# Routing rank matmuls moved to float32r: the `before`, `ones` and `hot` operands, their staging and their ordering

A Trainium2 kernel in raw Bass, reviewed for correctness before it was run.

## The reference

~~~python
import numpy as np
import jax
import jax.numpy as jnp
def _softmax(x, axis=-1):
    return jax.nn.softmax(x, axis=axis)
def _gelu(x):
    return jax.nn.gelu(x, approximate=True)
def _silu(x):
    return jax.nn.silu(x)
def _sigmoid(x):
    return jax.nn.sigmoid(x)
def _layernorm(x, axis=-1, eps=1e-05):
    m = jnp.mean(x, axis=axis, keepdims=True)
    v = jnp.var(x, axis=axis, keepdims=True)
    return (x - m) / jnp.sqrt(v + eps)
def _scatter_add(tgt, idx, src, axis=0):
    return tgt.at[idx].add(src)
def _segment_sum(src, seg, n):
    return jax.ops.segment_sum(src, seg, n)
kernel_name = 'mk_seq_postln_d1_jaxref_r8_bedf1a'
def setup_inputs(seed: int=0):
    np.random.seed(seed)
    _w = jnp.asarray
    def _L0_attn_setup():
        import jax, jax.numpy as jnp
        import numpy as np
        HIDDEN = 256
        HEADS = 8
        HEAD_DIM = HIDDEN // HEADS
        EPS = 1e-05
        def _position_thetas(head_dim, scale=10000.0):
            x = jnp.linspace(0.0, 1.0, head_dim // 2)
            thetas = 1.0 / scale ** x
            return jnp.repeat(thetas, 2)
        def _decay_gammas(num_heads):
            x = jnp.linspace(np.log(1 / 32), np.log(1 / 64), num_heads)
            return 1.0 - jnp.exp(x)
        def _decay_mask(n, s, gammas):
            qpos = jnp.arange(n, dtype=jnp.float32)[:, None]
            kpos = jnp.arange(s, dtype=jnp.float32)[None, :]
            dist = qpos - kpos
            dist = jnp.where(dist < 0, jnp.inf, dist)
            return gammas[:, None, None] ** dist[None]
        def _multiply_by_i(x):
            xe = x[..., ::2]
            xo = x[..., 1::2]
            return jnp.stack((-xo, xe), axis=-1).reshape(x.shape)
        def _theta_shift(x, sin, cos):
            return x * cos + _multiply_by_i(x) * sin
        key = jax.random.key(seed)
        ks = jax.random.split(key, 10)
        std = 0.02
        x = jax.random.normal(ks[0], (2, 512, HIDDEN), dtype=jnp.float32)
        def lin(k):
            return jax.random.normal(k, (HIDDEN, HIDDEN), dtype=jnp.float32) * std
        return {'x': x, 'w_q': lin(ks[1]), 'b_q': jnp.zeros((HIDDEN,), jnp.float32), 'w_k': lin(ks[2]), 'b_k': jnp.zeros((HIDDEN,), jnp.float32), 'w_v': lin(ks[3]), 'b_v': jnp.zeros((HIDDEN,), jnp.float32), 'w_g': lin(ks[4]), 'b_g': jnp.zeros((HIDDEN,), jnp.float32), 'w_o': lin(ks[5]), 'b_o': jnp.zeros((HIDDEN,), jnp.float32), 'gn_weight': jnp.ones((HIDDEN,), jnp.float32), 'gn_bias': jnp.zeros((HIDDEN,), jnp.float32)}
    _L0_attn_in = _L0_attn_setup()
    def _L0_ffn_setup():
        import jax, jax.numpy as jnp
        import numpy as np
        E, H, I = (8, 256, 512)
        TOP_K = 1
        B, S = (1, 256)
        key = jax.random.key(seed)
        ks = jax.random.split(key, 7)
        std = 0.02
        return {'hidden_states': jax.random.normal(ks[0], (B, S, H), dtype=jnp.float32), 'router_w': jax.random.normal(ks[1], (E, H), dtype=jnp.float32) * std, 'gate_up_proj': jax.random.normal(ks[2], (E, H, 2 * I), dtype=jnp.float32) * std, 'down_proj': jax.random.normal(ks[3], (E, I, H), dtype=jnp.float32) * std, 'shared_gate_w': jax.random.normal(ks[4], (H, I), dtype=jnp.float32) * std, 'shared_up_w': jax.random.normal(ks[5], (H, I), dtype=jnp.float32) * std, 'shared_down_w': jax.random.normal(ks[6], (I, H), dtype=jnp.float32) * std}
    _L0_ffn_in = _L0_ffn_setup()
    _d = {'L0_attn_x': _L0_attn_in['x'], 'L0_attn_w_q': _L0_attn_in['w_q'], 'L0_attn_b_q': _L0_attn_in['b_q'], 'L0_attn_w_k': _L0_attn_in['w_k'], 'L0_attn_b_k': _L0_attn_in['b_k'], 'L0_attn_w_v': _L0_attn_in['w_v'], 'L0_attn_b_v': _L0_attn_in['b_v'], 'L0_attn_w_g': _L0_attn_in['w_g'], 'L0_attn_b_g': _L0_attn_in['b_g'], 'L0_attn_w_o': _L0_attn_in['w_o'], 'L0_attn_b_o': _L0_attn_in['b_o'], 'L0_attn_gn_weight': _L0_attn_in['gn_weight'], 'L0_attn_gn_bias': _L0_attn_in['gn_bias'], 'L0_ffn_router_w': _L0_ffn_in['router_w'], 'L0_ffn_gate_up_proj': _L0_ffn_in['gate_up_proj'], 'L0_ffn_down_proj': _L0_ffn_in['down_proj'], 'L0_ffn_shared_gate_w': _L0_ffn_in['shared_gate_w'], 'L0_ffn_shared_up_w': _L0_ffn_in['shared_up_w'], 'L0_ffn_shared_down_w': _L0_ffn_in['shared_down_w']}
    _x0 = _d['L0_attn_x']
    _d['L0_attn_x'] = jax.random.normal(jax.random.fold_in(jax.random.key(seed), 1), (16, 256, 256), dtype=_x0.dtype)
    del _x0
    return _d
def reference(L0_attn_x, L0_attn_w_q, L0_attn_b_q, L0_attn_w_k, L0_attn_b_k, L0_attn_w_v, L0_attn_b_v, L0_attn_w_g, L0_attn_b_g, L0_attn_w_o, L0_attn_b_o, L0_attn_gn_weight, L0_attn_gn_bias, L0_ffn_router_w, L0_ffn_gate_up_proj, L0_ffn_down_proj, L0_ffn_shared_gate_w, L0_ffn_shared_up_w, L0_ffn_shared_down_w):
    def _L0_attn_ref(x, w_q, b_q, w_k, b_k, w_v, b_v, w_g, b_g, w_o, b_o, gn_weight, gn_bias):
        import jax, jax.numpy as jnp
        import numpy as np
        HIDDEN = 256
        HEADS = 8
        HEAD_DIM = HIDDEN // HEADS
        EPS = 1e-05
        def _position_thetas(head_dim, scale=10000.0):
            x = jnp.linspace(0.0, 1.0, head_dim // 2)
            thetas = 1.0 / scale ** x
            return jnp.repeat(thetas, 2)
        def _decay_gammas(num_heads):
            x = jnp.linspace(np.log(1 / 32), np.log(1 / 64), num_heads)
            return 1.0 - jnp.exp(x)
        def _decay_mask(n, s, gammas):
            qpos = jnp.arange(n, dtype=jnp.float32)[:, None]
            kpos = jnp.arange(s, dtype=jnp.float32)[None, :]
            dist = qpos - kpos
            dist = jnp.where(dist < 0, jnp.inf, dist)
            return gammas[:, None, None] ** dist[None]
        def _multiply_by_i(x):
            xe = x[..., ::2]
            xo = x[..., 1::2]
            return jnp.stack((-xo, xe), axis=-1).reshape(x.shape)
        def _theta_shift(x, sin, cos):
            return x * cos + _multiply_by_i(x) * sin
        B, N, _ = x.shape
        q = x @ w_q + b_q
        k = x @ w_k + b_k
        v = x @ w_v + b_v
        g = x @ w_g + b_g
        def split(t):
            return t.reshape(B, N, HEADS, HEAD_DIM).transpose(0, 2, 1, 3)
        q, k, v = (split(q), split(k), split(v))
        thetas = _position_thetas(HEAD_DIM)
        pos = jnp.arange(N, dtype=jnp.float32)[:, None] * thetas[None, :]
        sin = jnp.sin(pos)[None, None]
        cos = jnp.cos(pos)[None, None]
        q = _theta_shift(q, sin, cos)
        k = _theta_shift(k, sin, cos)
        gammas = _decay_gammas(HEADS)
        mask = _decay_mask(N, N, gammas)
        scale = HEAD_DIM ** 0.5
        sim = jnp.einsum('bhnd,bhsd->bhns', q, k / scale) * mask[None]
        ret = jnp.einsum('bhns,bhsd->bhnd', sim, v)
        ret = ret.transpose(0, 2, 1, 3).reshape(B, N, HIDDEN)
        r = ret.reshape(B, N, HEADS, HEAD_DIM)
        mean = r.mean(axis=-1, keepdims=True)
        var = r.var(axis=-1, keepdims=True)
        r = (r - mean) / jnp.sqrt(var + EPS)
        ret = r.reshape(B, N, HIDDEN) * gn_weight + gn_bias
        gate = jax.nn.silu(g) * ret
        return gate @ w_o + b_o
    def _L0_ffn_ref(hidden_states, router_w, gate_up_proj, down_proj, shared_gate_w, shared_up_w, shared_down_w):
        import jax, jax.numpy as jnp
        import numpy as np
        E, H, I = (8, 256, 512)
        TOP_K = 1
        B, S = (1, 256)
        orig_shape = hidden_states.shape
        x = hidden_states.reshape(-1, H)
        T = x.shape[0]
        logits = x @ router_w.T
        top_vals, top_idx = jax.lax.top_k(logits, TOP_K)
        scores = jnp.full_like(logits, -jnp.inf)
        scores = scores.at[jnp.arange(T)[:, None], top_idx].set(top_vals)
        scores = jax.nn.sigmoid(scores.astype(jnp.float32)).astype(logits.dtype)
        xr = x[None, :, :] * scores.T[:, :, None]
        gate_up = jnp.einsum('eth,ehf->etf', xr, gate_up_proj)
        gate, up = jnp.split(gate_up, 2, axis=-1)
        routed = jnp.einsum('etf,efh->eth', up * jax.nn.silu(gate), down_proj)
        routed_sum = routed.sum(axis=0)
        shared = jax.nn.silu(x @ shared_gate_w) * (x @ shared_up_w) @ shared_down_w
        return (shared + routed_sum).reshape(orig_shape)
    x = L0_attn_x
    x = _layernorm(x + _L0_attn_ref(x, L0_attn_w_q, L0_attn_b_q, L0_attn_w_k, L0_attn_b_k, L0_attn_w_v, L0_attn_b_v, L0_attn_w_g, L0_attn_b_g, L0_attn_w_o, L0_attn_b_o, L0_attn_gn_weight, L0_attn_gn_bias), axis=-1)
    x = _layernorm(x + _L0_ffn_ref(x, L0_ffn_router_w, L0_ffn_gate_up_proj, L0_ffn_down_proj, L0_ffn_shared_gate_w, L0_ffn_shared_up_w, L0_ffn_shared_down_w), axis=-1)
    return x
_drawn_inputs = setup_inputs
def setup_inputs(seed=0):
    import zlib
    import numpy as np
    out = dict(_drawn_inputs(seed))
    spreads = {'L0_attn_b_q': (0.0, 0.409),
     'L0_attn_b_k': (0.0, 0.1),
     'L0_attn_b_v': (0.0, 0.1),
     'L0_attn_b_g': (0.0, 0.441),
     'L0_attn_b_o': (0.0, 0.1),
     'L0_attn_gn_weight': (1.0, 0.6),
     'L0_attn_gn_bias': (0.0, 0.8)}
    factors = {'L0_ffn_router_w': 6.642,
     'L0_ffn_gate_up_proj': 6.261,
     'L0_ffn_down_proj': 6.254,
     'L0_ffn_shared_gate_w': 8.0,
     'L0_ffn_shared_up_w': 8.0,
     'L0_ffn_shared_down_w': 8.0}
    for name, (base, spread) in spreads.items():
        noise = np.random.default_rng([zlib.crc32(name.encode()), seed]).standard_normal(out[name].shape)
        drawn = base * np.exp(spread * noise) if base else spread * noise
        out[name] = jnp.asarray(drawn.astype(out[name].dtype))
    for name, factor in factors.items():
        out[name] = (out[name] * factor).astype(out[name].dtype)
    return out
~~~

## The kernel before

This version passed the check below.

Parts that the change does not touch are left out, as marked.

~~~python
from contextlib import ExitStack
import numpy as np
import concourse.bass as bass
from concourse import mybir
F32 = mybir.dt.float32
F32R = mybir.dt.float32r
I32 = mybir.dt.int32
ALU = mybir.AluOpType
ACT = mybir.ActivationFunctionType
X = mybir.AxisListType.X
P = 128
SEQS, SEQ, D = 16, 256, 256
HEADS = 8
HD = D // HEADS
HALF = HD // 2
PAIRS = SEQS // 2
TOK = 2 * SEQ
TILES = TOK // P
NTILE = SEQS * SEQ // P
KT = D // P
EXPERTS, FF = 8, 512
FT = FF // P
SLOTS = NTILE + EXPERTS - 1
TOKENS = SEQS * SEQ
EARLY = NTILE - TILES - (EXPERTS - 1)
ROWS = 5
BLANKS = 7
OUTS = 4
TURNS = 8
SEATS = (EXPERTS - 1) * TOKENS + SLOTS * P
SEAT = 3
EPS = 1e-5
N_IN = 8
ROUTE = 13
PASSES = ((0, 0), (0, 1), (1, 0))
def build(nc, x, w_q, b_q, w_k, b_k, w_v, b_v, w_g, b_g, w_o, b_o, gn_w, gn_b, router_w,
          gate_up, down, sh_gate, sh_up, sh_down, x_t, rotation, squares, token_seats, free_seats, out):
    ctx = ExitStack()
    with ctx:
        def scratch(name, shape, dt=F32):
            return nc.dram_tensor(name, shape, dt, kind="Internal").ap()
        def f32(ap):
            return ap.bitcast(F32)
        def tensors(stack):
            return lambda name, shape, dt=F32: stack.enter_context(nc.sbuf_tensor(name, shape, dt))
        xz_d = scratch("xz_d", [TOKENS + 1, 2 * D])
        seat_d = scratch("seat_d", [SEATS, SEAT], I32)
        sb = tensors(ctx)
        ident = sb("ident", [P, P])
        causal = sb("causal", [P, P])
        before = sb("before", [P, P])
        ones = sb("ones", [P, P])
        priority = sb("priority", [P, EXPERTS])
        slot_no = sb("slot_no", [P, SLOTS])
        warm = sb("warm", [P, 1])
        minus_half = sb("minus_half", [P, TILES * HEADS])
        bias_qk = sb("bias_qk", [P, 2, 2])
        bias_v = sb("bias_v", [P, D])
        bias_g = sb("bias_g", [P, KT])
        bias_o = sb("bias_o", [P, D])
        norm_w = sb("norm_w", [P, KT])
        norm_b = sb("norm_b", [P, KT])
        wr = sb("wr", [P, KT, 2, EXPERTS], F32R)
        raw_r = sb("raw_r", [P, KT, EXPERTS])
        mean_v = sb("mean_v", [P, KT, HEADS])
        mean_b = sb("mean_b", [P, HEADS])
        wo = sb("wo", [P, KT, D])
        wsd = sb("wsd", [P, FT, D])
        with ExitStack() as gates:
            gateT = tensors(gates)("gateT", [P, 2, KT, TOK])
# ... lines 71 to 74 left out
        slots_f = sb("slots_f", [P, EXPERTS])
        slot_end = sb("slot_end", [P, EXPERTS])
        skip = sb("skip", [P, EXPERTS])
        early_end = sb("early_end", [P, EXPERTS])
        early_n = sb("early_n", [P, EXPERTS])
        passed = sb("passed", [P, EARLY, EXPERTS - 1])
        skipped = sb("skipped", [P, EARLY, EXPERTS - 1])
        slot_e = sb("slot_e", [P, SLOTS])
        slot_ei = sb("slot_ei", [P, SLOTS], I32)
        slot_r = sb("slot_r", [P, SLOTS])
        slot_row = sb("slot_row", [P, SLOTS])
        slot_ri = sb("slot_ri", [P, SLOTS], I32)
        rest = sb("rest", [P, 2 * TOK - 2 * EARLY * (EXPERTS - 1) - 5 * SLOTS - 8 * EXPERTS])
        seats = sb("seats", [P, NTILE, SEAT], I32)
        stage = sb("stage", [P, TILES, SEAT], I32)
        place_i = sb("place_i", [P, TILES], I32)
        logits = sb("logits", [P, TILES, EXPERTS])
        top = sb("top", [P, TILES])
        hot = sb("hot", [P, TILES, EXPERTS])
        ranked = sb("ranked", [P, TILES, EXPERTS])
        first_of = sb("first_of", [P, TILES])
        start = sb("start", [P, TILES + 1, EXPERTS])
        spot = sb("spot", [P, TILES, EXPERTS])
        place = sb("place", [P, TILES])
        minus_one = sb("minus_one", [P, TILES])
        inv_e = sb("inv_e", [P, TILES])
        powed = sb("powed", [P, TILES])
        powed1 = sb("powed1", [P, TILES])
        zero = sb("zero", [P, EXPERTS])
        region = sb("region", [P, EXPERTS])
        seat = sb("seat", [P, SLOTS, SEAT], I32)
        x1T = sb("x1T", [P, 2, KT, TOK], F32R)
        x1 = sb("x1", [P, TILES, D])
        places = ExitStack()
        with places:
            p_sb = tensors(places)
            wsgu = p_sb("wsgu", [P, 2, 2, KT, FF], F32R)
# ... lines 112 to 177 left out
        duo = [ctx.enter_context(nc.psum_tensor(f"duo{i}", [P, 2, 512], F32)) for i in range(4)]
# ... lines 179 to 198 left out
        def new(name):
            return ctx.enter_context(nc.semaphore(name))
        class sig:
# ... lines 202 to 205 left out
            c_in = new("c_in")
            r_in = new("r_in")
            wqk_in = new("wqk_in")
            wv_in = new("wv_in")
# ... lines 210 to 259 left out
            gu_ps = new("gu_ps")
            sact_ok = new("sact_ok")
            h_ok = new("h_ok")
            h_top = new("h_top")
            h_rest = new("h_rest")
            wsd_hi = new("wsd_hi")
            wsd_lo = new("wsd_lo")
            lgT_ps = new("lgT_ps")
            lgT_ok = new("lgT_ok")
            lg_ps = new("lg_ps")
            lg_ok = new("lg_ok")
            dn_ps = new("dn_ps")
            zs_ok = new("zs_ok")
            zs_out = new("zs_out")
            zero_ok = new("zero_ok")
            zrow_out = new("zrow_out")
            free_out = new("free_out")
            route = new("route")
            hot_ok = new("hot_ok")
            rank_ps = new("rank_ps")
            place_ok = new("place_ok")
            pow_ok = new("pow_ok")
            pow1_ok = new("pow1_ok")
            score_ok = new("score_ok")
            ids_ok = new("ids_ok")
            scat = new("scat")
            plan = new("plan")
            plan_ok = new("plan_ok")
            egu_in = [new(f"egu_in{e}") for e in range(EXPERTS)]
            edn_in = new("edn_in")
            ew_hi = new("ew_hi")
            ew_lo = new("ew_lo")
            ew_lo2 = new("ew_lo2")
            xsT_ps = new("xsT_ps")
            xsT_hi = new("xsT_hi")
            xsT_lo = new("xsT_lo")
            eg_ps = new("eg_ps")
# ... lines 297 to 314 left out
        def x1_of(p):
            return x1_last if p == PAIRS - 1 else x1
        def in_parts(a):
            return 1 <= a < PAIRS - 1
# ... lines 319 to 332 left out
        def spread(vector, n=D):
            return bass.AP(vector.tensor, 0, [[0, P], [1, n]])
        def over(ap, n):
            return bass.AP(ap.tensor, ap.offset, [list(ap.ap[0]), [0, n], *[list(a) for a in ap.ap[1:]]])
        def each(ap, n):
# ... lines 338 to 340 left out
        def _(sp):
# ... lines 342 to 351 left out
            rot_part(2)
            rot_part(3)
            sp.dma_start(bias_g[:, :], b_g.rearrange("(p k) -> p k", k=KT)).then_inc(sig.bias_g_in, 16)
            sp.wait_ge(sig.xT_lo, KT)
            sp.dma_start(x_in[:, :, :], x_t[1].rearrange("p (k n) -> p k n", k=KT)).then_inc(sig.xin, 16)
            sp.wait_ge(sig.rot_in[3], 16)
            sp.wait_ge(sig.wg_in, 16)
            sp.dma_start(raw_gu[:, 0, :, :], sh_gate.rearrange("(k p) n -> p k n", p=P)).then_inc(sig.raw_in, 16)
            sp.dma_start(raw_gu[:, 1, :, :], sh_up.rearrange("(k p) n -> p k n", p=P)).then_inc(sig.raw_in, 16)
            sp.dma_start(raw_r[:, :, :], router_w.rearrange("p (k e) -> p k e", k=KT)).then_inc(sig.raw_in, 16)
            sp.dma_start(ident[:, :], squares[:, 0:P]).then_inc(sig.ident_in, 16)
            sp.dma_start(causal[:, :], squares[:, P:2 * P]).then_inc(sig.ident_in, 16)
            sp.dma_start(wo[:, :, :], w_o.rearrange("(k p) n -> p k n", p=P)).then_inc(sig.c_in, 16)
            sp.dma_start(bias_o[:, :], spread(b_o)).then_inc(sig.c_in, 16)
            sp.dma_start(norm_w[:, :], gn_w.rearrange("(p k) -> p k", k=KT)).then_inc(sig.c_in, 16)
            sp.dma_start(norm_b[:, :], gn_b.rearrange("(p k) -> p k", k=KT)).then_inc(sig.c_in, 16)
            sp.dma_start(x_res[:, :, :], tile_rows(x, 0, TILES)).then_inc(sig.xres_in, 16)
            sp.dma_start(wsd[:, :, :], sh_down.rearrange("(k p) n -> p k n", p=P)).then_inc(sig.r_in, 16)
            sp.dma_start(before[:, :], squares[:, 2 * P:3 * P]).then_inc(sig.r_in, 16)
            sp.dma_start(ones[:, :], squares[:, 3 * P:4 * P]).then_inc(sig.r_in, 16)
            sp.dma_start(priority[:, :], squares[:, 4 * P:4 * P + EXPERTS]).then_inc(sig.r_in, 16)
            sp.dma_start(slot_no[:, :], squares[:, 4 * P + EXPERTS:4 * P + EXPERTS + SLOTS]).then_inc(sig.r_in, 16)
            o = 4 * P + EXPERTS + SLOTS
            sp.dma_start(region[:, :], squares[:, o:o + EXPERTS]).then_inc(sig.r_in, 16)
            sp.dma_start(start[:, TILES, :], squares[:, o:o + EXPERTS]).then_inc(sig.r_in, 16)
            sp.dma_start(seats[:, :, :], token_seats.rearrange("p (t c) -> p t c", c=SEAT)).then_inc(sig.r_in, 16)
            sp.dma_start(seat_d, free_seats).then_inc(sig.free_out, 16)
            def gate_up_in(e):
                sp.dma_start(w_gu[:, e, :, :], gate_up[e].rearrange("(k p) n -> p k n", p=P))\
                    .then_inc(sig.egu_in[e], 16)
            gate_up_in(EXPERTS - 2)
            def step(t):
                if t and has(t + 1):
                    sp.wait_ge(sig.xT_lo, KT * (t + 1))
                    sp.dma_start(x_in[:, :, :], x_t[t + 1].rearrange("p (k n) -> p k n", k=KT)).then_inc(sig.xin, 16)
                if has(t - 2):
                    sp.wait_ge(sig.x1_ok, TILES * (t - 1))
                    if has(t - 1):
# ... lines 390 to 439 left out
        def _(act):
# ... lines 441 to 448 left out
            def x_hi(t):
                for k in range(KT):
                    act.wait_ge(sig.xin, 16 * (t + 1))
                    if t > 1:
                        act.wait_ge(sig.g_ps, KT * (t if t > 2 else t - 1))
                        act.wait_ge(sig.qk_ps, 4 * (t if t > 2 else t - 1))
                    nc.scalar.activation(xT_of(t)[:, 0, k, :], x_in[:, k, :], ACT.Copy).then_inc(sig.xT_hi, 1)
            x_hi(0)
            act.wait_ge(sig.wqk_in, 16 * 2)
            for g in range(2):
                cols = slice(P * g, P * (g + 1))
                nc.scalar.activation(wqk[:, :, 0, :, cols], raw_qk[:, :, :, cols], ACT.Copy).then_inc(sig.w_hi, 1)
            act.wait_ge(sig.center, 4)
            nc.scalar.activation(wvg[:, 0, :, 0:D], raw_vg[:, :, 0:D], ACT.Copy).then_inc(sig.w_hi, 1)
            act.wait_ge(sig.wg_in, 16)
            nc.scalar.activation(wvg[:, 0, :, D:2 * D], raw_vg[:, :, D:2 * D], ACT.Copy).then_inc(sig.w_hi, 1)
            def off_diagonal(a, j):
                act.wait_ge(sig.s_ps, 8 * a + j + 1)
                act.wait_ge(sig.av_ps, at(4 * a + j // 2 - 1))
                nc.scalar.activation(sims[:, j % 4, :, 1, :], sim_duo(a, j)[:, :, P:2 * P], ACT.Copy)\
                    .then_inc(sig.s_off, 1)
            def ret_copy(a, g):
                act.wait_ge(sig.av_ps, 4 * a + 2 * g + 2)
                act.wait_ge(sig.var_ok, 2 * a)
                nc.scalar.activation(retT[:, g, :], duo[2][:, g, :], ACT.Copy).then_inc(sig.retT_ok, 1)
            def squared(a):
                for i in range(2):
# ... lines 476 to 478 left out
            def x1_hi(f):
                for k in range(KT):
# ... lines 481 to 483 left out
                    if f == 0:
                        act.wait_ge(sig.g_ps, KT * 2)
                        act.wait_ge(sig.qk_ps, 4 * 2)
                    nc.scalar.activation(x1T[:, 0, k, :], x1T_duo(f)[:, k, :], ACT.Copy).then_inc(sig.x1T_hi, 1)
            def gate_act(t, parts=range(KT)):
                for k in parts:
# ... lines 490 to 494 left out
            def logits_copy(f):
                act.wait_ge(sig.lgT_ps, f + 1)
                act.wait_ge(sig.lg_ps, f)
                nc.scalar.activation(lgT[:, :], x1_duo(f)[0:2 * EXPERTS, 0, :], ACT.Copy).then_inc(sig.lgT_ok, 1)
            def shared_act(f, j):
                act.wait_ge(sig.gu_ps, 2 * FT * f + 2 * j + 1)
# ... lines 501 to 503 left out
            def h_high(f, j):
                if h_parts(f):
                    act.wait_ge(sig.h_ok, FT * f + j + 1)
                    act.wait_ge(sig.dn_ps, 2 * f)
                    nc.scalar.activation(hT_hi[:, j, :], s_act[:, j % 2, :], ACT.Copy).then_inc(sig.h_top, 1)
            def y_scaled(a):
                for k in range(KT):
# ... lines 511 to 515 left out
            def y_top(a):
                for k in range(KT):
                    act.wait_ge(sig.yT_ok, KT * a + k + 1)
                    nc.scalar.activation(yT_hi[:, k, :], yT[:, k, :], ACT.Copy).then_inc(sig.yT_top, 1)
            def first_norm(f):
                act.wait_ge(sig.nmr_ok, f + 1)
                if x1_of(f) is x1:
                    act.wait_ge(sig.x1_out, 16 * f)
                    act.wait_ge(sig.x1T_ps, KT * f)
# ... lines 525 to 528 left out
            def expert_hi(e):
# ... lines 530 to 539 left out
                elif e == 7:
                    act.wait_ge(sig.o_ps, 2 * (PAIRS - 1))
                nc.scalar.activation(w_gu_hi[:, e, :, :], w_gu[:, e, :, :], ACT.Copy).then_inc(sig.ew_hi, 1)
            def later_weights_hi():
                act.wait_ge(sig.raw_in, 16 * 3)
                nc.scalar.activation(wsgu[:, :, 0, :, :], raw_gu[:, :, :, :], ACT.Copy).then_inc(sig.w_hi, 1)
                nc.scalar.activation(wr[:, :, 0, :], raw_r[:, :, :], ACT.Copy).then_inc(sig.w_hi, 1)
                act.wait_ge(sig.c_in, 16 * 4)
                act.wait_ge(sig.w_lo, 4)
                nc.scalar.activation(wo_s[:, 0, :, :], wo[:, :, :], ACT.Copy).then_inc(sig.w_hi, 1)
            x_hi(1)
            gate_act(0)
            for t in range(1, PAIRS + 2):
# ... lines 553 to 602 left out
                        y_scaled(a)
                        expert_hi(2)
                    shared_act(f, 2)
                    h_high(f, 2)
                    if t == PAIRS:
                        expert_hi(3)
                    shared_act(f, 3)
                    h_high(f, 3)
                    if t == PAIRS:
                        expert_hi(4)
                if has(a) and t < PAIRS:
                    y_scaled(a)
                    if in_parts(a):
                        y_top(a)
                    if t == 3:
                        expert_hi(EXPERTS - 2)
                    if t == 1:
                        act.wait_ge(sig.r_in, 16 * N_IN)
                        act.wait_ge(sig.w_lo, 4)
                        nc.scalar.activation(wsd_s[:, 0, :, :], wsd[:, :, :], ACT.Copy).then_inc(sig.wsd_hi, 1)
            act.wait_ge(sig.gu_ps, 2 * FT * PAIRS)
            for e in range(4):
                act.dma_start(w_dn[:, e, :, :], down[e].rearrange("(k p) n -> p k n", p=P)).then_inc(sig.edn_in, 16)
            def rows_hi(s):
                if is_slot(s):
                    act.wait_ge(sig.xsT_ps, at(s + 1))
                    act.wait_ge(sig.eg_ps, at(2 * s))
                    nc.scalar.activation(xsT[:, 0, :, :], duo[3][:, 0, 0:D].rearrange("p (k n) -> p k n", k=KT),
                                         ACT.Copy).then_inc(sig.xsT_hi, 1)
            rows_hi(0)
            for s in range(SLOTS):
                act.wait_ge(sig.eg_ps, 2 * s + 1)
                if s:
                    act.wait_ge(sig.eh_ok, s)
                nc.scalar.activation(e_act[:, :], duo[s % 2][:, 0, :], ACT.Silu, scale=f32(seat[:, s, :])[:, 2:3])\
                    .then_inc(sig.e_act_ok, 1)
                rows_hi(s + 1)
                act.wait_ge(sig.ehT_ps, s + 1)
                if s:
                    act.wait_ge(sig.ed_ps, s)
                nc.scalar.activation(ehT[:, :, :], duo[2][:, 0, :].rearrange("p (f n) -> p f n", f=FT), ACT.Copy)\
                    .then_inc(sig.ehT_ok, 1)
        @block.gpsimd
        def _(pool):
# ... lines 647 to 671 left out
            def residual(a):
                pool.wait_ge(sig.c_in, 16 * 4)
                pool.wait_ge(sig.xres_in, 16 * (a + 1))
                nc.gpsimd.tensor_tensor(x_res[:, :, :], x_res[:, :, :], over(bias_o[:, :], TILES),
                                        ALU.add).then_inc(sig.xb_ok, 1)
            def norm_scales(f):
                pool.wait_ge(sig.mv_ok, TILES * (f + 1))
                nc.gpsimd.tensor_scalar(ln_e[:, :], mv[:, :, 1], EPS, None, ALU.add).then_inc(sig.lne_ok, 1)
                nc.gpsimd.tensor_tensor(nm[:, :], mv[:, :, 0], minus_one[:, :], ALU.mult).then_inc(sig.nm_ok, 1)
                pool.wait_ge(sig.lne_ok, f + 1)
                pool.wait_ge(sig.x1_ok, TILES * f)
# ... lines 683 to 685 left out
                pool.wait_ge(sig.lnr_ok, f + 1)
                nc.gpsimd.tensor_tensor(nmr[:, :], nm[:, :], ln_r[:, :], ALU.mult).then_inc(sig.nmr_ok, 1)
            def expert_rest(e, n):
                pool.wait_ge(sig.ew_hi, n)
                nc.gpsimd.tensor_tensor(w_gu[:, e, :, :].bitcast(F32R), w_gu[:, e, :, :], f32(w_gu_hi[:, e, :, :]),
                                        ALU.subtract).then_inc(sig.ew_lo2, 1)
            def seat_scores(p):
                pool.wait_ge(sig.scat, 16 * TILES * p)
                pool.wait_ge(sig.free_out, 16)
                pool.wait_ge(sig.r_in, 16 * N_IN)
                nc.gpsimd.tensor_copy(stage[:, :, 0:2], seats[:, TILES * p:TILES * p + TILES, 0:2])\
                    .then_inc(sig.ids_ok, 1)
                pool.wait_ge(sig.route, ROUTE * p + 2)
                nc.gpsimd.tensor_tensor(powed[:, :], inv_e[:, :], top[:, :], ALU.pow).then_inc(sig.pow_ok, 1)
                pool.wait_ge(sig.pow_ok, p + 1)
# ... lines 701 to 781 left out
        def _(dve):
# ... lines 783 to 806 left out
            def masked(a, quad):
                for j in range(2 * quad, 2 * quad + 2):
# ... lines 809 to 811 left out
                    mask = bass.AP(causal[:, :].tensor, 0, [[P, P], [0, 2], [0, 2], [1, P]])
                    nc.vector.tensor_tensor(sims[:, j % 4, :, 0::2, :], src, mask, ALU.mult).then_inc(sig.s_diag, 1)
            def v_biased(t):
                for i in range(2):
                    dve.wait_ge(sig.v_ps, 2 * t + i + 1)
                    dve.wait_ge(sig.av_ps, 4 * t)
                    nc.vector.tensor_tensor(v[:, 2 * i:2 * i + 2, :], duo[0][:, i, :].rearrange("p (q n) -> p q n", q=2),
                                            over(bias_v[:, :], 2), ALU.add).then_inc(sig.v_ok, 1)
            def x1_lo(f):
                for k in range(KT):
# ... lines 822 to 831 left out
            def group_norm(a, halves=range(2)):
                if a == 0:
                    dve.wait_ge(sig.zrow_out, 16)
                for i in halves:
                    dve.wait_ge(sig.rstd_ok, 2 * a + i + 1)
                    dve.wait_ge(sig.yT_ps, a)
                    nc.vector.tensor_tensor(
                        y[:, 2 * i:2 * i + 2, :].rearrange("p q (h d) -> p (q h) d", d=HD),
                        duo[3][:, i, :].rearrange("p (h d) -> p h d", d=HD),
                        each(rstd[:, 16 * i:16 * i + 16], HD), ALU.mult)\
                        .then_inc(sig.rn_ok, 1)
            def gated(a):
                for k in range(KT):
                    dve.wait_ge(sig.yT_n, KT * a + k + 1)
                    dve.wait_ge(sig.gate_ok, KT * a + k + 1)
                    nc.vector.tensor_tensor(yT[:, k, :], yT[:, k, :], gateT[:, a % 2, k, :], ALU.mult)\
                        .then_inc(sig.yT_ok, 1)
            def y_rest(a):
# ... lines 850 to 853 left out
            def shared_product(f, j):
# ... lines 855 to 857 left out
                to = s_act[:, j % 2, :] if h_parts(f) else hT[:, j, :]
                nc.vector.tensor_tensor(to, duo[j % 2][:, 1, :], s_act[:, j % 2, :], ALU.mult)\
                    .then_inc(sig.h_ok, 1)
            def h_low(f, j):
# ... lines 862 to 922 left out
            def plan_early():
                dve.wait_ge(sig.route, ROUTE * (PAIRS - 1))
                nc.vector.memset(zero[:, :], 0.0).then_inc(sig.plan, 1)
                counted(1, 0)
                nc.vector.tensor_tensor_scan(early_end[:, :], slots_f[:, :], zero[:, :], 0.0, ALU.add, ALU.add)\
                    .then_inc(sig.plan, 1)
                nc.vector.tensor_scalar(skip[:, :], slots_f[:, :], -float(P), float(TOKENS), ALU.mult, ALU.add)\
                    .then_inc(sig.plan, 1)
                dve.wait_ge(sig.plan, 7)
                nc.vector.tensor_tensor(passed[:, :, :], each(slot_no[:, 0:EARLY], EXPERTS - 1),
                                        over(early_end[:, 0:EXPERTS - 1], EARLY), ALU.is_ge).then_inc(sig.plan, 1)
                dve.wait_ge(sig.plan, 8)
                nc.vector.tensor_tensor(skipped[:, :, :], passed[:, :, :], over(skip[:, 0:EXPERTS - 1], EARLY), ALU.mult)\
                    .then_inc(sig.plan, 1)
                nc.vector.tensor_reduce(slot_e[:, 0:EARLY], passed[:, :, :], X, ALU.add).then_inc(sig.plan, 1)
# ... lines 938 to 940 left out
                nc.vector.scalar_tensor_tensor(out=slot_row[:, 0:EARLY], in0=slot_no[:, 0:EARLY], scalar=float(P),
                                               in1=slot_r[:, 0:EARLY], op0=ALU.mult, op1=ALU.add).then_inc(sig.plan, 1)
                nc.vector.tensor_copy(slot_ei[:, 0:EARLY], slot_e[:, 0:EARLY]).then_inc(sig.plan_ok, 1)
                dve.wait_ge(sig.plan, 12)
                nc.vector.tensor_copy(slot_ri[:, 0:EARLY], slot_row[:, 0:EARLY]).then_inc(sig.plan_ok, 1)
            def plan_counts():
                dve.wait_ge(sig.route, ROUTE * PAIRS)
                counted(12, P - 1)
                nc.vector.tensor_scalar(early_end[:, :], early_end[:, :], float(EARLY), None, ALU.min).then_inc(sig.plan, 1)
# ... lines 950 to 960 left out
            def plan_late():
                late = SLOTS - EARLY
                dve.wait_ge(sig.plan, 22)
                nc.vector.tensor_tensor(passed[:, 0:late, :], each(slot_no[:, 0:late], EXPERTS - 1),
                                        over(slot_end[:, 0:EXPERTS - 1], late), ALU.is_ge).then_inc(sig.plan, 1)
                nc.vector.tensor_scalar(skip[:, 0:EXPERTS - 1], skip[:, 0:EXPERTS - 1], float(P), float(TOKENS),
                                        ALU.mult, ALU.add).then_inc(sig.plan, 1)
                dve.wait_ge(sig.plan, 24)
                nc.vector.tensor_tensor(skipped[:, 0:late, :], passed[:, 0:late, :], over(skip[:, 0:EXPERTS - 1], late),
                                        ALU.mult).then_inc(sig.plan, 1)
                nc.vector.tensor_reduce(slot_e[:, EARLY:SLOTS], passed[:, 0:late, :], X, ALU.add).then_inc(sig.plan, 1)
                nc.vector.tensor_scalar(slot_row[:, EARLY:SLOTS], slot_no[:, 0:late], early_n[:, 0:1], float(P),
                                        ALU.add, ALU.mult).then_inc(sig.plan, 1)
                dve.wait_ge(sig.plan, 25)
                nc.vector.tensor_reduce(slot_r[:, EARLY:SLOTS], skipped[:, 0:late, :], X, ALU.add).then_inc(sig.plan, 1)
                dve.wait_ge(sig.plan, 28)
                nc.vector.tensor_copy(slot_ei[:, EARLY:SLOTS], slot_e[:, EARLY:SLOTS]).then_inc(sig.plan_ok, 1)
                nc.vector.tensor_tensor(slot_row[:, EARLY:SLOTS], slot_row[:, EARLY:SLOTS], slot_r[:, EARLY:SLOTS], ALU.add)\
                    .then_inc(sig.plan, 1)
                dve.wait_ge(sig.plan, 29)
                nc.vector.tensor_copy(slot_ri[:, EARLY:SLOTS], slot_row[:, EARLY:SLOTS]).then_inc(sig.plan_ok, 1)
            def choose(p):
                dve.wait_ge(sig.lg_ps, p + 1)
                dve.wait_ge(sig.r_in, 16 * N_IN)
                parts = x1_duo(p)[:, 1, 0:2 * TILES * EXPERTS].rearrange("p (q h e) -> p q h e", h=2, e=EXPERTS)
                nc.vector.tensor_reduce(logits[:, :, :], parts.rearrange("p q h e -> p q e h"), X, ALU.add)\
                    .then_inc(sig.route, 1)
                dve.wait_ge(sig.route, at(ROUTE * p + 1))
                dve.wait_ge(sig.pow_ok, at(p))
                nc.vector.tensor_reduce(top[:, :], logits[:, :, :], X, ALU.max).then_inc(sig.route, 1)
                dve.wait_ge(sig.route, at(ROUTE * p + 2))
                nc.vector.tensor_tensor(hot[:, :, :], logits[:, :, :], each(top[:, :], EXPERTS), ALU.is_equal)\
                    .then_inc(sig.route, 1)
                dve.wait_ge(sig.route, at(ROUTE * p + 3))
                nc.vector.tensor_tensor(ranked[:, :, :], hot[:, :, :], over(priority[:, :], TILES), ALU.mult)\
                    .then_inc(sig.route, 1)
                dve.wait_ge(sig.route, at(ROUTE * p + 4))
                nc.vector.tensor_reduce(first_of[:, :], ranked[:, :, :], X, ALU.max).then_inc(sig.route, 1)
                dve.wait_ge(sig.route, at(ROUTE * p + 5))
                nc.vector.tensor_tensor(hot[:, :, :], ranked[:, :, :], each(first_of[:, :], EXPERTS), ALU.is_equal)\
                    .then_inc(sig.hot_ok, 1)
            def go_on(p):
                dve.wait_ge(sig.route, at(ROUTE * p))
                nc.vector.tensor_copy(start[:, 0, :], start[:, TILES, :]).then_inc(sig.route, 1)
            def find_seats(p):
                dve.wait_ge(sig.rank_ps, at(p + 1))
                totals = x1_duo(p)[:, 1, 3 * TILES * EXPERTS:4 * TILES * EXPERTS].rearrange("p (q e) -> p q e", e=EXPERTS)
                ranks = x1_duo(p)[:, 1, 2 * TILES * EXPERTS:3 * TILES * EXPERTS].rearrange("p (q e) -> p q e", e=EXPERTS)
                for q in range(TILES):
                    dve.wait_ge(sig.route, at(ROUTE * p + 6 + q))
                    nc.vector.tensor_tensor(start[:, q + 1, :], start[:, q, :], totals[:, q, :], ALU.add)\
                        .then_inc(sig.route, 1)
                dve.wait_ge(sig.route, at(ROUTE * p + 10))
                nc.vector.tensor_tensor(spot[:, :, :], ranks, start[:, 0:TILES, :], ALU.add).then_inc(sig.route, 1)
                dve.wait_ge(sig.route, at(ROUTE * p + 11))
                dve.wait_ge(sig.hot_ok, at(p + 1))
                nc.vector.tensor_tensor(spot[:, :, :], spot[:, :, :], hot[:, :, :], ALU.mult).then_inc(sig.route, 1)
                dve.wait_ge(sig.route, at(ROUTE * p + 12))
                nc.vector.tensor_reduce(place[:, :], spot[:, :, :], X, ALU.add).then_inc(sig.route, 1)
                dve.wait_ge(sig.route, at(ROUTE * p + 13))
                dve.wait_ge(sig.scat, at(16 * TILES * p))
                nc.vector.tensor_copy(place_i[:, :], place[:, :]).then_inc(sig.place_ok, 1)
            nc.vector.memset(y[:, 0:2, :], 0.0).then_inc(sig.blank_ok, 1)
            x_lo(0)
            dve.wait_ge(sig.wqk_in, 16 * 2)
            for g in range(2):
                cols = slice(P * g, P * (g + 1))
                dve.wait_ge(sig.w_hi, g + 1)
                nc.vector.tensor_tensor(wqk[:, :, 1, :, cols], raw_qk[:, :, :, cols], f32(wqk[:, :, 0, :, cols]),
                                        ALU.subtract).then_inc(sig.w_lo, 1)
            def rest_of_vg(n, cols):
                dve.wait_ge(sig.w_hi, n)
                nc.vector.tensor_tensor(wvg[:, 1, :, cols], raw_vg[:, :, cols], f32(wvg[:, 0, :, cols]), ALU.subtract)\
                    .then_inc(sig.w_lo, 1)
            dve.wait_ge(sig.first_in, 16 * 2)
# ... lines 1036 to 1043 left out
            for k in range(KT):
                nc.vector.scalar_tensor_tensor(out=v_heads[:, k], in0=each(mean_v[:, k, :], HD), scalar=-1.0 / HD,
                                               in1=v_heads[:, k], op0=ALU.mult, op1=ALU.add).then_inc(sig.center, 1)
            products(0, 1)
            rest_of_vg(3, slice(0, D))
            nc.vector.scalar_tensor_tensor(out=b_heads, in0=each(mean_b[:, :], HD), scalar=-1.0 / HD,
                                           in1=b_heads, op0=ALU.mult, op1=ALU.add).then_inc(sig.center, 1)
            swap(0, 0)
            rest_of_vg(4, slice(D, 2 * D))
# ... lines 1053 to 1170 left out
            def slot_act(s):
# ... lines 1172 to 1175 left out
                nc.vector.scalar_tensor_tensor(out=eh[:, :], in0=duo[s % 2][:, 1, :], scalar=f32(seat[:, s, :])[:, 2:3],
                                               in1=e_act[:, :], op0=ALU.mult, op1=ALU.mult).then_inc(sig.eh_ok, 1)
            def slot_sum(s):
                dve.wait_ge(sig.ed_ps, s + 1)
# ... lines 1180 to 1188 left out
            def slot_norm(s):
                dve.wait_ge(sig.mv2_ok, s + 1)
                dve.wait_ge(sig.lnr2_ok, s + 1)
                nc.vector.tensor_scalar(of[:, s % OUTS, :], of[:, s % OUTS, :], mv2[:, s % 2, 0:1],
                                        ln2_r[:, s % 2:s % 2 + 1], ALU.subtract, ALU.mult).then_inc(sig.of_ok, 1)
            rows_lo(0)
            shared_sum(PAIRS - 1, 1)
# ... lines 1196 to 1213 left out
        def _(pe):
# ... lines 1215 to 1221 left out
            def project(t, s):
                side, g = s % 2, s // 2
                if t == 0:
                    pe.wait_ge(sig.xT_hi, KT)
                    pe.wait_ge(sig.w_hi, g + 1)
                    for n, (a, b) in enumerate(PASSES):
                        if n == 1:
                            pe.wait_ge(sig.xT_lo, KT)
# ... lines 1230 to 1351 left out
            def router(f):
                pe.wait_ge(sig.x1T_lo, KT * (f + 1))
                if f == 0:
                    pe.wait_ge(sig.w_lo, 6)
                    pe.wait_ge(sig.r_in, 16 * N_IN)
                for k in range(KT):
                    for part in range(2):
# ... lines 1359 to 1367 left out
                            else:
                                pe.wait_ge(sig.gate_ok, KT * (f + 3))
                        elif has(f + 1):
                            pe.wait_ge(sig.s_diag, 8 * (f + 2))
                        else:
                            pe.wait_ge(sig.h_ok, FT * f)
                    else:
                        pe.wait_ge(sig.h_ok, FT * f + j - 1)
                three(duo[j % 2][:, i, :], lambda part, k: wsgu[:, i, part, k, j * P:(j + 1) * P],
                      lambda part, k: x1T[:, part, k, :], KT).then_inc(sig.gu_ps, 1)
            def logits_transposes(f):
                pe.wait_ge(sig.lgT_ok, f + 1)
                for q in range(TILES):
                    last = nc.tensor.transpose(x1_duo(f)[:, 1, 2 * q * EXPERTS:2 * (q + 1) * EXPERTS],
                                               lgT[:, q * P:(q + 1) * P], ident[0:2 * EXPERTS, 0:2 * EXPERTS])
                last.then_inc(sig.lg_ps, 1)
            def rank(f):
                pe.wait_ge(sig.hot_ok, f + 1)
                w = TILES * EXPERTS
                flat = hot[:, :, :].rearrange("p t e -> p (t e)")
                mm(x1_duo(f)[:, 1, 2 * w:3 * w], before[:, :], flat, start=True, stop=True)
                mm(x1_duo(f)[:, 1, 3 * w:4 * w], ones[:, :], flat, start=True, stop=True).then_inc(sig.rank_ps, 1)
            def y_transposes(a):
                pe.wait_ge(sig.rn_ok, 2 * (a + 1))
                for k in range(KT):
                    for q in range(TILES):
                        last = nc.tensor.transpose(duo[3][:, k, q * P:(q + 1) * P], y[:, q, k * P:(k + 1) * P], ident[:, :])
                last.then_inc(sig.yT_ps, 1)
            def slot_transposes(s):
                if is_slot(s):
                    if s == 0:
                        pe.wait_ge(sig.lgT_ok, PAIRS)
                    rows_wait(pe, s)
                    pe.wait_ge(sig.xsT_lo, at(s))
                    for k in range(KT):
                        last = nc.tensor.transpose(duo[3][:, 0, k * P:(k + 1) * P], xz[:, s % ROWS, k * P:(k + 1) * P], ident[:, :])
                    last.then_inc(sig.xsT_ps, 1)
            def shared_down(f, half):
                def down_part(q, parts):
                    if h_parts(f):
                        for n in parts:
                            for m, (a, b) in enumerate(PASSES):
                                left = hT_lo(n) if a else hT_hi[:, n, :]
                                last = mm(duo[2][:, q // 2, D * (q % 2):D * (q % 2 + 1)], left[:, q * P:(q + 1) * P],
# ... lines 1412 to 1417 left out
                if half == 0:
                    if f == PAIRS - 1:
                        pe.wait_ge(sig.zs_ok, 2 * f)
                    else:
                        pe.wait_ge(sig.route, ROUTE * f + 11)
                    if f == 0:
                        pe.wait_ge(sig.wsd_lo, 1)
# ... lines 1425 to 1605 left out
_INS = ["L0_attn_x", "L0_attn_w_q", "L0_attn_b_q", "L0_attn_w_k", "L0_attn_b_k", "L0_attn_w_v", "L0_attn_b_v",
# ... lines 1607 to 1609 left out
def kernel(**inputs):
# ... lines 1611 to 1614 left out
    def give(name, a):
        arrays[name] = a
        args.append(nc.dram_tensor(name, a.shape, mybir.dt.from_np(a.dtype), kind="ExternalInput").ap())
# ... lines 1618 to 1632 left out
    args.append(nc.dram_tensor("out_rows", (TOKENS + P, D), F32, kind="ExternalOutput").ap())
# ... lines 1634 to 1637 left out
~~~

## The change

The two matmuls in `rank` count, for every token, how many earlier tokens of its tile chose the same expert and how many tokens each tile sends to it. Their operands hold only zeros and ones, so float32r represents them exactly and the matmuls can leave the plain fp32 path. The two constant squares are loaded into `x1`, which holds nothing yet, and ScalarE copies them into float32r tiles. A new semaphore, `counts_ok`, tells TensorE that both copies are done, and VectorE reads `hot` through an fp32 view.

~~~diff
--- before.py
+++ after.py
@@ -47,10 +47,10 @@
         seat_d = scratch("seat_d", [SEATS, SEAT], I32)
         sb = tensors(ctx)
         ident = sb("ident", [P, P])
         causal = sb("causal", [P, P])
-        before = sb("before", [P, P])
-        ones = sb("ones", [P, P])
+        before = sb("before", [P, P], F32R)
+        ones = sb("ones", [P, P], F32R)
         priority = sb("priority", [P, EXPERTS])
         slot_no = sb("slot_no", [P, SLOTS])
         warm = sb("warm", [P, 1])
         minus_half = sb("minus_half", [P, TILES * HEADS])
@@ -89,9 +89,9 @@
         stage = sb("stage", [P, TILES, SEAT], I32)
         place_i = sb("place_i", [P, TILES], I32)
         logits = sb("logits", [P, TILES, EXPERTS])
         top = sb("top", [P, TILES])
-        hot = sb("hot", [P, TILES, EXPERTS])
+        hot = sb("hot", [P, TILES, EXPERTS], F32R)
         ranked = sb("ranked", [P, TILES, EXPERTS])
         first_of = sb("first_of", [P, TILES])
         start = sb("start", [P, TILES + 1, EXPERTS])
         spot = sb("spot", [P, TILES, EXPERTS])
@@ -274,8 +274,9 @@
             zero_ok = new("zero_ok")
             zrow_out = new("zrow_out")
             free_out = new("free_out")
             route = new("route")
+            counts_ok = new("counts_ok")
             hot_ok = new("hot_ok")
             rank_ps = new("rank_ps")
             place_ok = new("place_ok")
             pow_ok = new("pow_ok")
@@ -366,10 +367,10 @@
             sp.dma_start(norm_w[:, :], gn_w.rearrange("(p k) -> p k", k=KT)).then_inc(sig.c_in, 16)
             sp.dma_start(norm_b[:, :], gn_b.rearrange("(p k) -> p k", k=KT)).then_inc(sig.c_in, 16)
             sp.dma_start(x_res[:, :, :], tile_rows(x, 0, TILES)).then_inc(sig.xres_in, 16)
             sp.dma_start(wsd[:, :, :], sh_down.rearrange("(k p) n -> p k n", p=P)).then_inc(sig.r_in, 16)
-            sp.dma_start(before[:, :], squares[:, 2 * P:3 * P]).then_inc(sig.r_in, 16)
-            sp.dma_start(ones[:, :], squares[:, 3 * P:4 * P]).then_inc(sig.r_in, 16)
+            sp.dma_start(x1[:, 0, 0:P], squares[:, 2 * P:3 * P]).then_inc(sig.r_in, 16)
+            sp.dma_start(x1[:, 0, P:2 * P], squares[:, 3 * P:4 * P]).then_inc(sig.r_in, 16)
             sp.dma_start(priority[:, :], squares[:, 4 * P:4 * P + EXPERTS]).then_inc(sig.r_in, 16)
             sp.dma_start(slot_no[:, :], squares[:, 4 * P + EXPERTS:4 * P + EXPERTS + SLOTS]).then_inc(sig.r_in, 16)
             o = 4 * P + EXPERTS + SLOTS
             sp.dma_start(region[:, :], squares[:, o:o + EXPERTS]).then_inc(sig.r_in, 16)
@@ -617,8 +618,10 @@
                     if t == 3:
                         expert_hi(EXPERTS - 2)
                     if t == 1:
                         act.wait_ge(sig.r_in, 16 * N_IN)
+                        for n, exact in enumerate((before, ones)):
+                            nc.scalar.activation(exact[:, :], x1[:, 0, n * P:(n + 1) * P], ACT.Copy).then_inc(sig.counts_ok, 1)
                         act.wait_ge(sig.w_lo, 4)
                         nc.scalar.activation(wsd_s[:, 0, :, :], wsd[:, :, :], ACT.Copy).then_inc(sig.wsd_hi, 1)
             act.wait_ge(sig.gu_ps, 2 * FT * PAIRS)
             for e in range(4):
@@ -991,9 +994,9 @@
                 dve.wait_ge(sig.route, at(ROUTE * p + 2))
                 nc.vector.tensor_tensor(hot[:, :, :], logits[:, :, :], each(top[:, :], EXPERTS), ALU.is_equal)\
                     .then_inc(sig.route, 1)
                 dve.wait_ge(sig.route, at(ROUTE * p + 3))
-                nc.vector.tensor_tensor(ranked[:, :, :], hot[:, :, :], over(priority[:, :], TILES), ALU.mult)\
+                nc.vector.tensor_tensor(ranked[:, :, :], f32(hot[:, :, :]), over(priority[:, :], TILES), ALU.mult)\
                     .then_inc(sig.route, 1)
                 dve.wait_ge(sig.route, at(ROUTE * p + 4))
                 nc.vector.tensor_reduce(first_of[:, :], ranked[:, :, :], X, ALU.max).then_inc(sig.route, 1)
                 dve.wait_ge(sig.route, at(ROUTE * p + 5))
@@ -1013,9 +1016,9 @@
                 dve.wait_ge(sig.route, at(ROUTE * p + 10))
                 nc.vector.tensor_tensor(spot[:, :, :], ranks, start[:, 0:TILES, :], ALU.add).then_inc(sig.route, 1)
                 dve.wait_ge(sig.route, at(ROUTE * p + 11))
                 dve.wait_ge(sig.hot_ok, at(p + 1))
-                nc.vector.tensor_tensor(spot[:, :, :], spot[:, :, :], hot[:, :, :], ALU.mult).then_inc(sig.route, 1)
+                nc.vector.tensor_tensor(spot[:, :, :], spot[:, :, :], f32(hot[:, :, :]), ALU.mult).then_inc(sig.route, 1)
                 dve.wait_ge(sig.route, at(ROUTE * p + 12))
                 nc.vector.tensor_reduce(place[:, :], spot[:, :, :], X, ALU.add).then_inc(sig.route, 1)
                 dve.wait_ge(sig.route, at(ROUTE * p + 13))
                 dve.wait_ge(sig.scat, at(16 * TILES * p))
@@ -1382,8 +1385,10 @@
                                                lgT[:, q * P:(q + 1) * P], ident[0:2 * EXPERTS, 0:2 * EXPERTS])
                 last.then_inc(sig.lg_ps, 1)
             def rank(f):
                 pe.wait_ge(sig.hot_ok, f + 1)
+                if f == 0:
+                    pe.wait_ge(sig.counts_ok, 2)
                 w = TILES * EXPERTS
                 flat = hot[:, :, :].rearrange("p t e -> p (t e)")
                 mm(x1_duo(f)[:, 1, 2 * w:3 * w], before[:, :], flat, start=True, stop=True)
                 mm(x1_duo(f)[:, 1, 3 * w:4 * w], ones[:, :], flat, start=True, stop=True).then_inc(sig.rank_ps, 1)
~~~

## The check

The check is the build for the chip, then a run in the instruction-level simulator with its race detector on. The run must end, and the outputs must be finite and agree with the reference within bounds. The ways it can end:

A. it passes
B. a data race: two accesses to the same memory (SBUF, PSUM or DRAM) that nothing orders, a PSUM bank conflict among them
C. a semaphore race: a wait that different increments can meet, or an increment or clear that is not ordered with a wait and can change what the wait sees
D. deadlock or hang: instructions wait on each other for ever, whether the build finds the cycle, the simulator stops, or the run times out
E. NaN or inf turns up in an output or on the way
F. wrong values: finite, but they differ from the reference by more than the check allows
G. a read of memory that was never written or still holds another tile's data, or an access out of bounds
H. the build refuses the kernel: no space, an operand or instruction that the hardware rules do not allow, or a check of the builder such as low-precision accumulation
I. the chip stops the program with an error

## The review, before the run

**Staging in `x1`.** This is the riskiest part. Two DMAs now write `x1[:, 0, 0:P]` and `x1[:, 0, P:2 * P]`. Since D = 256 = 2P, the halves are disjoint and fill tile 0 exactly.

ScalarE reads them after `act.wait_ge(sig.r_in, 16 * N_IN)`. The `r_in` transfers are `wsd`, the two squares, `priority`, `slot_no`, `region`, `start` and `seats`. That is eight, or 128 increments, so the wait demands every one of them and no partial mix can satisfy it.

The next writer of `x1` should be `first_norm(0)`, also on ScalarE. The copies sit in the `t == 1` trip under `has(a)`, where a = t − 1 = 0. The norm works on f = t − 2, so its first call falls at t = 2. This agrees with SP's `has(t - 2)` and `x1_ok, TILES * (t - 1)`. The DMA write therefore precedes the read by semaphore, and the read precedes the overwrite in ScalarE's program order.

That last pair is write-after-read on one strictly in-order engine, and ScalarE never waits on `counts_ok`. A later instruction on that queue cannot overtake the earlier read. The stale-data hazard known for same-engine pairs is read-after-write, which does not occur here.

The remaining doubt is an early user of `x1` in the lines left out. `x1T` clearly doubles as an early `xT`: `x1_hi` waits for `g_ps` and `qk_ps` of two pairs when f is 0. For `x1`, the visible part of `first_norm` protects only against `x1_out` and `x1T_ps` of earlier pairs. Nothing shown makes `x1` an early buffer.

**`before` and `ones`.** ScalarE writes each once and increments `counts_ok` twice in total. TensorE waits for 2 in `rank(0)`. Later trips follow on the same queue, and the tiles are never rewritten.

**Deadlock.** The ScalarE block already waited on `r_in` at this point. The copies come before `w_lo`, at the end of t = 1, while `rank(0)` belongs to the f = 0 work of the next trip. ScalarE needs nothing from `rank(0)` to reach the copies, so no cycle is added.

**`hot`.** Both `is_equal` writes now output float32r. The two visible VectorE reads use `f32(hot[:, :, :])`, and the matmul reads the tile as float32r. The `route` and `hot_ok` waits are unchanged, and `find_seats` still waits for `rank_ps` before the next pair.

**Operand rules.** Both operands of each matmul are now float32r, each produced by an engine write with float32r output. The squares go by plain fp32 DMA into fp32 `x1`, so no DMA cast is requested from SP. M is 128, so the full column group that float32r forces does no harm. N is TILES·EXPERTS = 32. The outputs are columns 64:96 and 96:128 of one bank, clear of the logits in 0:64.

**PSUM.** Both matmuls start and stop in one instruction, so the second start clears bits that no open group needs. TensorE waits for `hot_ok`, which follows VectorE's reduction of the logits from that bank, so bank access stays ordered.

**Numerics.** Zeros and ones are exact in float32r, and the sums are small integers in fp32 PSUM. Ranks and totals do not change.

**Space and semaphores.** The element size stays four bytes, so the stacked layout with `rest` does not shift. One more semaphore should fit, though the full list is not visible.

**Least trust:** `x1` as a landing place, because the startup views are not all shown. After that comes the same-engine overwrite as the race detector sees it.

A 0.82, B 0.07, C 0.01, D 0.02, E 0.01, F 0.02, G 0.01, H 0.04, I 0.00

Forecast: A

## The result

The version failed with a data race.

~~~text
RaceCondition: Single-core race (core 0)
WRITE(x1) without proper synchronization with prior op READ(x1) which is Activation instruction #47, but this WRITE is only synchronized with Activation instructions through #46.
Prior Instruction I-859 : ACT Activation wait:S[r_in]>=128 out=[dt.float32r@before_set:[[128, 128], [1, 128]]] in=[dt.float32@x1_set:[[1024, 128], [1, 128]], 0, 1, 0] func=ActivationFunctionType.Copy  update:S[counts_ok]++1
Current Instruction I-867 : ACT Activation wait:S[zs_ok]>=0 out=[dt.float32@x1_set:[[1024, 128], [1, 256]]] in=[dt.float32@x_res_set:[[1024, 128], [1, 256]], dt.float32@nmr_set:[[4, 128], [1, 1]], dt.float32@ln_r_set:[[4, 128], [1, 1]], 0] func=ActivationFunctionType.Identity  update:S[x1_ok]++1
~~~

## The repair

A later version passed the same check. Against the failing version:

~~~diff
--- before.py
+++ after.py
@@ -514,18 +514,20 @@
                     act.wait_ge(sig.o_ps, 2 * a)
                     nc.scalar.activation(yT[:, k, :], duo[3][:, k, :], ACT.Identity, bias=norm_b[:, k:k + 1],
                                          scale=norm_w[:, k:k + 1]).then_inc(sig.yT_n, 1)
             def y_top(a):
                 for k in range(KT):
                     act.wait_ge(sig.yT_ok, KT * a + k + 1)
                     nc.scalar.activation(yT_hi[:, k, :], yT[:, k, :], ACT.Copy).then_inc(sig.yT_top, 1)
             def first_norm(f):
                 act.wait_ge(sig.nmr_ok, f + 1)
+                if f == 0:
+                    act.wait_ge(sig.counts_ok, 2)
                 if x1_of(f) is x1:
                     act.wait_ge(sig.x1_out, 16 * f)
                     act.wait_ge(sig.x1T_ps, KT * f)
                     act.wait_ge(sig.zs_ok, 2 * f)
                 for q in range(TILES):
                     nc.scalar.activation(x1_of(f)[:, q, :], x_res[:, q, :], ACT.Identity, bias=nmr[:, q:q + 1],
                                          scale=ln_r[:, q:q + 1]).then_inc(sig.x1_ok, 1)
             def expert_hi(e):
                 act.wait_ge(sig.egu_in[e], 16)
~~~

## Why

**The fault.** The change makes tile 0 of `x1` a landing place for the two constant squares. ScalarE reads them back with `nc.scalar.activation(exact[:, :], x1[:, 0, n * P:(n + 1) * P], ACT.Copy).then_inc(sig.counts_ok, 1)`. Later on the same engine, `first_norm` overwrites that tile with `nc.scalar.activation(x1_of(f)[:, q, :], x_res[:, q, :], ...)`. Between the two, ScalarE waits on nothing that says the copies have finished.

**Reading the message.** I-859 writes `before` from 128 columns of `x1`, so it is the n = 0 copy. I-867 writes 256 columns of `x1` and carries `wait:S[zs_ok]>=0`. That is `act.wait_ge(sig.zs_ok, 2 * f)` with f = 0. Only q = 0 overlaps tile 0, so I-867 is the first write of `first_norm(0)`.

**Why no wait covers it.** At f = 0 the three guards on `x1` are empty: `16 * f`, `KT * f` and `2 * f` are all 0. Of the waits in `first_norm`, only `act.wait_ge(sig.nmr_ok, f + 1)` has a real target there. The copies signal through `counts_ok` alone, and its only waiter is TensorE in `rank(0)`. `rank(0)` needs `hot`, which needs logits made from the normalised rows, so it comes after `first_norm(0)`. Therefore `nmr_ok` cannot carry `counts_ok`. Whether the signal of a later ScalarE instruction, such as `wsd_hi`, reaches it lies in lines left out, and there the message decides.

The message agrees: the write is ordered after ScalarE instructions through #46, and the read is #47. The ScalarE instruction just before the copies in that trip is the last of `y_scaled(a)`, or of `y_top(a)` if `in_parts(a)` holds. Its result feeds the rows being normalised. Taking it as #46 fits the code, but the message does not name it.

So the checker does not count program order on ScalarE as ordering a read before a later write. It wants a semaphore chain that covers the read's completion.

**The repair.** `if f == 0:` and `act.wait_ge(sig.counts_ok, 2)` in `first_norm` supply that chain. Each copy increments once and the copies run in one trip only, so a value of 2 means both reads have ended. The copies stand earlier in ScalarE's code, so the wait cannot block itself. One trip is enough, because no later trip reads the squares from `x1`. This is a real ordering by completion, not a way of hiding the access from the checker.

The wait also covers the `ones` copy, which reads columns 128 to 255 of the same tile. That pair is unordered in the failing version in the same way. The message names only the first conflict, so a report on the second is not run.

**Unrelated lines.** The float32r types, the `f32(hot[:, :, :])` views and TensorE's `pe.wait_ge(sig.counts_ok, 2)` play no part and stay as they were. The loads into `x1` are ordered before the copies by `r_in`: eight transfers, 128 increments.

**Not settled.** The evidence does not show whether the unrepaired version would compute right values. A staging tile that nothing else writes would also remove the conflict, but that is not run.

## On a chip

Harm on a chip looks unlikely, but nothing shown settles it. The Trainium skill, "PSUM — Partial Sum Buffer", calls ScalarE's queue strict FIFO, and the code puts the `ones` copy and the 1024-element-per-partition `wsd_s` copy between the read of the `before` square and the overwrite. The same-engine hazard measured in the Trainium skill, "VectorE: DVE Perf Modes", is read-after-write; no measurement of write-after-read is given.

## The review in hindsight

The review found the exact pair and dismissed it. It wrote "That last pair is write-after-read on one strictly in-order engine, and ScalarE never waits on `counts_ok`. A later instruction on that queue cannot overtake the earlier read." Its argument was about the hardware queue. The check is a race detector, and the review assumed without checking that the detector accepts program order on one engine.

The code offered a test. `first_norm` guards its overwrite of `x1` with one semaphore after another, `x1_out`, `x1T_ps` and `zs_ok`, and the change added a reader without adding a guard. Putting f = 0 into those waits gives 0, 0 and 0, which leaves `nmr_ok`. Following `counts_ok` to its single waiter in `rank`, downstream of `first_norm(0)`, shows that `nmr_ok` does not carry `counts_ok`. Whether a later ScalarE signal such as `wsd_hi` reaches it lies in lines left out, so the guard had to be taken as missing until shown.

The review did rank "the same-engine overwrite as the race detector sees it" second among the places to trust least, yet gave B only 0.07. Its checks of `r_in`, the operand types, PSUM and deadlock were not contradicted by the run.

## What to carry to other kernels

When a change borrows an idle buffer for staging, list every later writer of it and find the semaphore by which each learns that the staging read has finished. Do this even when reader and writer are on the same engine, because this race detector did not take program order as ordering a read before a later write. Put the first trip's number into the existing guards: waits whose target is a multiple of the trip number are empty at trip 0, which is when a startup loan of the buffer ends.
